# A change to a kernel

A Trainium2 kernel in raw Bass. Each change is traced through the code before it is run; then its result is given, and at the end why.

## The inputs

From the reference program:

~~~python
kernel_name = 'mk_xattn_seq_d1_seqx_r2_0bd140'
~~~

The reference program's inputs, by name, type and shape:

~~~text
x: float32 [16, 512, 512]
ctx_1024: float32 [16, 512, 512]
mask_BxSxS2_ik1: int32 [16, 512, 512]
L0_xattn_Wq: float32 [512, 512]
L0_xattn_bq: float32 [512]
L0_xattn_Wk: float32 [512, 512]
L0_xattn_bk: float32 [512]
L0_xattn_Wv: float32 [512, 512]
L0_xattn_bv: float32 [512]
L0_xattn_Wo: float32 [512, 512]
L0_xattn_bo: float32 [512]
L0_xattn_ln_g: float32 [512]
L0_xattn_ln_b: float32 [512]
~~~

## The kernel

This version passes the check below. Parts that the changes do not touch are left out, as marked.

~~~python
from contextlib import ExitStack
import concourse.bass as bass
from concourse import mybir
FP32 = mybir.dt.float32
FP32R = mybir.dt.float32r
BF16 = mybir.dt.bfloat16
INT32 = mybir.dt.int32
ALU = mybir.AluOpType
ACT = mybir.ActivationFunctionType
AX = mybir.AxisListType
NB = 16
L = 512
H = 512
P = 128
NH = 16
D = H // NH
HG = P // D
NG = NH // HG
NC = L // P
NK = H // P
EPS = 1e-5
SCALE = float(D) ** -0.5
MASKED = float(2 ** 60)
ROOT = float(2 ** 30)
LOWEST = -3.0e38
FULL = 16
UPS = NG * NC
UNITS = NB * UPS
GROUPS = NB * NG
LOOK = 6
START = -15
END = UNITS + 2
LAST = GROUPS - 1
SS, PS, CS, VS, WS = 3, 3, 4, 4, 2
MADE = 2 * NG
AWAKE = {-12: 9, -10: 4, -9: 4, -8: 4, -7: 4, -6: 4}
KEPT = 4
STACKED = 3 * FULL
ROWS_IN = 2 * FULL
class Plan:
    SLOT = {0: ("V", 0, 3), 1: ("O", -1, 0), 2: ("O", -1, 1), 3: ("O", -1, 2), 4: ("Q", 1, 0),
# ... lines 42 to 44 left out
    FIRST_SLOT = {4: ("O", -1, 3), 5: ("K", 1, 0), 6: ("Q", 1, 0)}
    FIRST_CASTS = {-15: ((0, 0), (0, 1)), -14: ((0, 2), (0, 3)), -13: ((1, 0), (1, 1)),
                   -12: ((1, 2), (1, 3))}
    CASTS = {15: ((1, 0), (1, 1)), 0: ((1, 2), (1, 3)), 3: ((0, 0), (0, 1)),
             4: ((0, 2), (0, 3))}
    SPLITS = {0: ((1, 0), (1, 1)), 1: ((1, 2), (1, 3)), 4: ((0, 0), (0, 1), (0, 2), (0, 3))}
    BY_VECTOR = (8, 9, 10)
    MASKS = {13: 0, 14: 1, 15: 2, 1: 3}
    MAKE = {-7: ("K", 0, 2), -6: ("Q", 0, 2), -5: ("Q", 0, 3), -4: ("K", 0, 3)}
    LOADED = (4, 3, 4, 5)
    BIASED = (None, None, 2, 1)
    NORMED, SCALED = (7, 7, 8, 6), (8, 10, 9, 7)
    def __init__(self):
        self.at, self.no, self.qk, self.v, self.o, self.unit = {}, {}, {}, {}, {}, {}
        self.qk_list = []
        for y in range(START, END):
# ... lines 61 to 67 left out
            self.no[tile] = len(self.no)
            if kind in "QK":
                self.qk[tile] = len(self.qk_list)
                self.qk_list.append(tile)
            else:
# ... lines 73 to 83 left out
    def score(self, y, h):
        a = y + LOOK
        return ("A", a // NC, a % NC, h) if 0 <= a < UNITS else None
    def sums(self, y):
        g, k = divmod(y - 4, NC)
        return ("S", g) if k == 0 and 0 <= g < GROUPS else None
    def stack_group(self, y):
        g, k = divmod(y + 8, NC)
        return g if k == 0 and 0 <= g < GROUPS else None
    def mask(self, y):
        s, kc = (y + 3) // UPS, self.MASKS.get(y % UPS)
        return ("M", s, kc) if kc is not None and 0 <= s < NB else None
    def casts(self, y, when):
        if y in self.FIRST_CASTS:
            return [(0, use, t) for use, t in self.FIRST_CASTS[y]]
        seq = y // UPS + (2 if y % UPS > 8 else 1)
        return [(seq, use, t) for use, t in when.get(y % UPS, ())] if 0 < seq < NB else []
    def by_vector(self, tile):
        y = self.unit[tile]
        return y > 0 and y % UPS in self.BY_VECTOR
    def rows_ahead(self, y, leads):
        return [self.at[y + lead] for n, lead in enumerate(leads)
                if lead and self.at.get(y + lead, "-")[0] == "O" and self.at[y + lead][2] == n]
    def rows_due(self, y, lags):
        return [self.at[y - lag] for n, lag in enumerate(lags)
                if self.at.get(y - lag, "-")[0] == "O" and self.at[y - lag][2] == n]
    def split_group(self, y):
        g, k = divmod(y - 5, NC)
        return g if k == 0 and 0 <= g < LAST and g % NG else None
    def first_group(self, y):
        g, k = divmod(y, UPS)
        return NG * g if k == 8 and 0 <= g < NB else None
    def max_group(self, y):
        g, k = divmod(y + 2, NC)
        return g if k == 0 and 0 <= g < GROUPS else None
    def tile(self, y):
        return self.at.get(y)
    def before(self, tile):
        same = [y for t, y in self.unit.items() if y < self.unit[tile]
                and (t in self.second_bank) == (tile in self.second_bank)]
        return self.at[max(same)] if same else None
PLAN = Plan()
def deviations(n):
    seq, at = divmod(n, NC)
    return 2 * seq + (at + 1 if seq == NB - 1 else 1 + at // 3)
def cast_no(seq, use, t):
    return 2 * NK * seq + NK * (1 - use if seq else use) + t
def xattn_program(nc, x, xT, cT, mask, WqT, WkT, WvT, WoT, bq, bk, bv, bo, ln_g, ln_b, out):
    w_scratch = nc.dram_tensor("w_scratch", (2 * NG, P, 2, NK, P), FP32, kind="Internal").ap()
    stack_scratch = nc.dram_tensor("stack_scratch", (2, KEPT, 2, P, L), FP32, kind="Internal").ap()
    max_scratch = nc.dram_tensor("max_scratch", (2, HG, 2, HG, NC, D), FP32, kind="Internal").ap()
    with ExitStack() as ctx:
        def sb(name, shape, dt=FP32):
            return ctx.enter_context(nc.sbuf_tensor(name, shape, dt))
        def banks(name, n):
            return ctx.enter_context(nc.psum_tensor(name, [P, n, L], FP32))
        with ExitStack() as landed:
            def land(name, shape):
                return landed.enter_context(nc.sbuf_tensor(name, shape, FP32))
            c_raw, x_raw = land("c_raw", [P, NK, L]), land("x_raw", [P, NK, L])
            wo_raw = land("wo_raw", [P, NK, H])
            mask_raw = land("mask_raw", [P, CS, L]), land("mask_raw2", [P, CS, L])
            bv_all = mask_raw[1][:, 1].rearrange("p (g c) -> p g c", g=NG)
        c_lo, x_lo = sb("c_lo", [P, NK, L], FP32R), sb("x_lo", [P, NK, L], FP32R)
        wo_lo = sb("wo_lo", [P, NK, H], FP32R)
        ctx_hi, ctx_lo = sb("ctx_hi", [P, CS, L], FP32R), sb("ctx_lo", [P, CS, L], FP32R)
        qk_lo = sb("qk_lo", [P, L], FP32R)
        wv_hi, wv_lo = sb("wv_hi", [P, NK, H], FP32R), sb("wv_lo", [P, NK, H], FP32R)
        w_tile = sb("w_tile", [P, WS, 2, NK, P], FP32R)
        wo_hi = sb("wo_hi", [P, NK, H], FP32R)
        c_hi, x_hi = sb("c_hi", [P, NK, L], FP32R), sb("x_hi", [P, NK, L], FP32R)
        q_stack = sb("q_stack", [P, SS * HG, L], FP32R)
        k_stack = sb("k_stack", [P, SS * HG, L], FP32R)
        qk_hi = sb("qk_hi", [P, L], FP32R)
        maxes = sb("maxes", [P, 2, HG, NC])
        max_parts = sb("max_parts", [P, 2, HG, NC], FP32R)
        max_turns = sb("max_turns", [P, D])
        v = sb("v", [P, VS, H])
        bias = sb("bias", [P, NC, L], BF16)
        biasT = sb("biasT", [P, NC, L], BF16)
        probs = sb("probs", [P, PS, HG, L])
        total = sb("total", [P, HG, L])
        rows = sb("rows", [P, NC, L])
        bo_all = sb("bo_all", [P, H])
        g_all, b_all = sb("g_all", [P, H]), sb("b_all", [P, H])
        recipT = sb("recipT", [P, NK, P])
        ident_bf = sb("ident_bf", [P, P], BF16)
        ones = sb("ones", [P, D])
        bq_s, bk_s, bv_s = sb("bq_s", [P, NG]), sb("bk_s", [P, NG]), sb("bv_s", [P, NG])
        recip = sb("recip", [P, L // D])
        stats = sb("stats", [P, NC, 6])
        moments = sb("moments", [P, NC, 2])
        rstd = sb("rstd", [P, NC])
        shift = sb("shift", [P, NC])
        masked_t, warm = sb("masked_t", [P, 1]), sb("warm", [P, 1])
        eps_t, half_t = sb("eps_t", [P, NC]), sb("half_t", [P, NC])
        exp_banks = banks("exp_banks", HG)
        ring = banks("ring", 2)
        ctx_bank = banks("ctx_bank", 1)
        proj_bank = banks("proj_bank", 1)
        def sem(name):
            return ctx.enter_context(nc.semaphore(name))
        wv_loaded, wk_loaded, wq_loaded, wo_loaded = (
            sem("wv_loaded"), sem("wk_loaded"), sem("wq_loaded"), sem("wo_loaded"))
        qk_bias_loaded, consts_loaded = sem("qk_bias_loaded"), sem("consts_loaded")
        consts_made = sem("consts_made")
        wq_scaled, bq_scaled = sem("wq_scaled"), sem("bq_scaled")
        first_hi, first_lo = sem("first_hi"), sem("first_lo")
        wk_split, wq_split, wv_split = sem("wk_split"), sem("wq_split"), sem("wv_split")
        banks_written, table_loaded = sem("banks_written"), sem("table_loaded")
        bv_wide = sem("bv_wide")
        bv_wo = sem("bv_wo")
        bo_ready = sem("bo_ready")
        wk_scratch, wq_scratch = sem("wk_scratch"), sem("wq_scratch")
        seeded = sem("seeded")
        scored = sem("scored")
        exps = sem("exps")
        ctx_mm = sem("ctx_mm")
        ring_filled = sem("ring_filled")
        ring_free = sem("ring_free")
        proj_done = sem("proj_done")
        hi_out, lo_out, v_out, o_out = sem("hi_out"), sem("lo_out"), sem("v_out"), sem("o_out")
        adds = sem("adds")
        sums_recip = sem("sums_recip")
        recip_wide = sem("recip_wide")
        normed = sem("normed")
        max_rounded, max_split, max_turned = sem("max_rounded"), sem("max_split"), sem("max_turned")
        max_stored = sem("max_stored")
        max_loaded = [sem(f"max_loaded{n}") for n in range(SS)]
        halves_kept, minus_ones = sem("halves_kept"), sem("minus_ones")
        q_stacked = [sem(f"q_stacked{n}") for n in range(SS)]
        k_stacked = [sem(f"k_stacked{n}") for n in range(SS)]
        tail_done, tail_biased = sem("tail_done"), sem("tail_biased")
        mask_scaled, o_biased = sem("mask_scaled"), sem("o_biased")
        w_loaded = [[sem(f"w_loaded{n}_{part}") for part in range(2)] for n in range(WS)]
        in_loaded = [[sem(f"{k}_loaded{n}") for n in range(NC)] for k in ("c", "x", "mask")]
        wo_split, row_biased = sem("wo_split"), sem("row_biased")
        ctx_rounded, ctx_split = sem("ctx_rounded"), sem("ctx_split")
        rows_loaded = [sem(f"rows_loaded{n}") for n in range(NC)]
        rows_stored = [sem(f"rows_stored{n}") for n in range(NC)]
        hi_split, lo_split, bias_ready = sem("hi_split"), sem("lo_split"), sem("bias_ready")
        row_stats, row_moments = sem("row_stats"), sem("row_moments")
        eps_added, rstd_ready = sem("eps_added"), sem("rstd_ready")
        mean_scaled, shift_ready = sem("mean_scaled"), sem("shift_ready")
        row_normed, row_scaled, row_done = sem("row_normed"), sem("row_scaled"), sem("row_done")
        def landing(use, t):
            if use < 2:
                return (c_raw, x_raw)[use][:, t]
            return mask_raw[t % 2][:, 2 + t // 2].bitcast(INT32)
        wk_raw = probs[:, 0].rearrange("p t (n c) -> p t n c", n=NG)
        wq_raw = probs[:, 1].rearrange("p t (n c) -> p t n c", n=NG)
        def by_tile(t):
            return t.rearrange("p n (t c) -> p t n c", t=NK).bitcast(FP32R)
        def make_weights(eng, ops, tile):
            i = PLAN.qk[tile]
            src = (wq_raw if tile[0] == "Q" else wk_raw)[:, :, tile[2]]
            if i >= WS:
                eng.wait_ge(proj_done, PLAN.no[PLAN.qk_list[i - WS]] + 1)
            if i:
                eng.wait_ge(first_lo, i)
            ops.tensor_copy(w_tile[:, i % WS, 0], src).then_inc(first_hi, 1)
            eng.wait_ge(first_hi, i + 1)
            ops.tensor_tensor(w_tile[:, i % WS, 1], src, w_tile[:, i % WS, 0].bitcast(FP32),
                              ALU.subtract).then_inc(first_lo, 1)
        def last_bank(n):
            other = 1 - PLAN.ring["S", LAST] % 2
            return (proj_bank[:, 0], ring[:, other], exp_banks[:, 2], exp_banks[:, 3])[n]
        def bank(tile):
            return (ctx_bank if tile in PLAN.second_bank else proj_bank)[:, 0]
        block = ctx.enter_context(nc.Block())
        @block.sync
        def _(sp):
            def load_weight(w, dst, done):
                sp.dma_start(dst, w.rearrange("(t p) n -> p t n", p=P)).then_inc(done, FULL)
            def load_input(seq, use, tiles=range(NC)):
                if use == 0 and seq:
                    sp.wait_ge(proj_done, PLAN.no["V", seq - 1, NC - 1] + 1)
                elif use == 1 and seq:
                    sp.wait_ge(proj_done, PLAN.no["Q", seq - 1, NG - 1] + 1)
                elif seq >= 2:
                    sp.wait_ge(proj_done, PLAN.no["O", seq - 2, NC - 1] + 1)
                elif seq:
                    sp.wait_ge(wk_scratch, 2 * FULL)
                for t in tiles:
                    sp.dma_start(landing(use, t),
                                 (cT, xT, mask)[use][seq, t * P:(t + 1) * P, :]).then_inc(
                                     in_loaded[use][t], FULL)
            def scratch(w, parts, split, done):
                sp.wait_ge(split, 2)
                for part in range(2):
                    sp.dma_start(w_scratch[w * NG:(w + 1) * NG, :, part].rearrange("n p t c -> p n (t c)"),
                                 parts[part]).then_inc(done, FULL)
            def load_weights(tile):
                i = PLAN.qk[tile]
                if i < MADE:
                    return
                sp.wait_ge(proj_done, PLAN.no[PLAN.qk_list[i - WS]] + 1)
                sp.wait_ge(wk_scratch if tile[0] == "K" else wq_scratch, 2 * FULL)
                w = (0 if tile[0] == "K" else NG) + tile[2]
                for part in range(2):
                    sp.dma_start(w_tile[:, i % WS, part].bitcast(FP32), w_scratch[w, :, part]).then_inc(
                        w_loaded[i % WS][part], FULL)
            def load_row(tile):
                n = PLAN.o[tile]
                if n >= NC:
                    sp.wait_ge(rows_stored[n % NC], FULL * (n // NC))
                else:
                    sp.wait_ge(wq_scratch, 2 * FULL)
                sp.dma_start(rows[:, n % NC], x[tile[1], tile[2] * P:(tile[2] + 1) * P, :]).then_inc(
                    rows_loaded[n % NC], FULL)
            def store_row(tile):
                n = PLAN.o[tile]
                sp.wait_ge(row_done, n + 1)
                sp.dma_start(out[tile[1], tile[2] * P:(tile[2] + 1) * P, :], rows[:, n % NC]
                             ).then_inc(rows_stored[n % NC], FULL)
            load_weight(WkT, probs[:, 0], wk_loaded)
            load_input(0, 0)
            load_weight(WqT, probs[:, 1], wq_loaded)
            load_input(0, 1)
            for dst, src in ((bk_s, bk), (bq_s, bq)):
                sp.dma_start(dst[:, :], src).then_inc(qk_bias_loaded, FULL)
            load_weight(WvT, probs[:, 2], wv_loaded)
            load_input(0, 2)
            def keep_halves(tile):
                g, i = tile[1] * NG + tile[2], PLAN.qk[tile]
                done = (q_stacked if tile[0] == "Q" else k_stacked)
                if g >= KEPT:
                    sp.wait_ge(done[(g - KEPT) % SS], STACKED * ((g - KEPT) // SS + 1))
                kept = stack_scratch[0 if tile[0] == "Q" else 1, g % KEPT]
                sp.wait_ge(hi_out, i + 1)
                sp.dma_start(kept[0], qk_hi[:, :].bitcast(FP32)).then_inc(halves_kept, FULL)
                sp.wait_ge(lo_out, i + 1)
                sp.dma_start(kept[1], qk_lo[:, :].bitcast(FP32)).then_inc(halves_kept, FULL)
            def stack(kind, g):
                if g >= SS:
                    sp.wait_ge(scored, 2 * NC * (g - SS + 1))
                sp.wait_ge(halves_kept, 2 * FULL * (PLAN.qk[kind, g // NG, g % NG] + 1))
                dst, done = (q_stack, q_stacked) if kind == "Q" else (k_stack, k_stacked)
                kept = stack_scratch[0 if kind == "Q" else 1, g % KEPT]
                for part, src in enumerate((0, 1, 0) if kind == "Q" else (0, 0, 1)):
                    sp.dma_start(
                        dst[part * D:(part + 1) * D, g % SS * HG:(g % SS + 1) * HG, :].bitcast(FP32),
                        kept[src].rearrange("(h d) n -> d h n", d=D)).then_inc(done[g % SS], FULL)
            def store_maxes(g):
                sp.wait_ge(max_turned, g + 1)
                if g >= 2:
                    sp.wait_ge(max_loaded[(g - 2) % SS], ROWS_IN * ((g - 2) // SS + 1))
                if g >= SS:
                    sp.wait_ge(scored, 2 * NC * (g - SS + 1))
                sp.dma_start(max_scratch[g % 2].rearrange("b a h c i -> (b a h c) i"),
                             max_turns[:, :]).then_inc(max_stored, FULL)
            def load_maxes(g):
                sp.wait_ge(max_stored, FULL * (g + 1))
                for part in range(2):
                    row = q_stack[3 * D + part:3 * D + part + 1, g % SS * HG:(g % SS + 1) * HG, :]
                    sp.dma_start(
                        row.bitcast(FP32).rearrange("p h (c b i) -> p (h c) b i", c=NC, b=HG),
                        max_scratch[g % 2, :, part:part + 1].rearrange("b a h c i -> a (h c) b i")
                    ).then_inc(max_loaded[g % SS], FULL)
            for y in range(START, END):
                if PLAN.stack_group(y) and y >= 0:
                    stack("Q", PLAN.stack_group(y))
                if PLAN.max_group(y) is not None:
                    store_maxes(PLAN.max_group(y))
                tile = PLAN.tile(y + 1)
                if tile and tile[0] in "QK":
                    load_weights(tile)
                tile = PLAN.tile(y - 1)
                if tile and tile[0] in "QK":
                    keep_halves(tile)
                    if PLAN.qk[tile] < 2:
                        stack(tile[0], 0)
                if PLAN.stack_group(y) and y < 0:
                    stack("Q", PLAN.stack_group(y))
                if PLAN.max_group(y) is not None:
                    load_maxes(PLAN.max_group(y))
                seq, at = y // UPS + 1, y % UPS
                if at == 7 and 0 < seq < NB:
                    load_input(seq, 2, (0, 1))
                if PLAN.stack_group(y + 1):
                    stack("K", PLAN.stack_group(y + 1))
                if y == -1:
                    scratch(1, (total[:, :, :], rows[:, :, :]), wq_split, wq_scratch)
                if y == 2:
                    scratch(0, (ctx_hi[:, :].bitcast(FP32), ctx_lo[:, :].bitcast(FP32)), wk_split,
                            wk_scratch)
                if at == 8 and 0 < seq < NB:
                    load_input(seq, 2, (2, 3))
                for tile in PLAN.rows_ahead(y, PLAN.LOADED):
                    load_row(tile)
                if at == 1 and 0 < seq < NB:
                    load_input(seq, 0)
                if at == 13 and 0 < seq < NB - 1 or y == -2:
                    load_input(seq + 1, 1)
                if y == 3:
                    load_weight(WoT, wo_raw[:, :, :], wo_loaded)
                    for dst, src in ((bv_s, bv), (bo_all, bo), (g_all, ln_g), (b_all, ln_b)):
                        sp.dma_start(dst[:, :], src).then_inc(consts_loaded, FULL)
                for tile in PLAN.rows_due(y - 1, PLAN.SCALED):
                    store_row(tile)
                if y == UNITS - 2:
                    for n in range(NC - 1):
                        load_row(("O", NB - 1, n))
            load_row(("O", NB - 1, NC - 1))
            for n in range(NC):
                store_row(("O", NB - 1, n))
            for n in range(NC):
                sp.wait_ge(rows_stored[n], FULL * NB)
        @block.gpsimd
        def _(pool):
            ident = total[:, 0, 0:P]
            nc.gpsimd.memset(ident, 0.0).then_inc(consts_made, 1)
            nc.gpsimd.memset(eps_t[:, :], EPS).then_inc(consts_made, 1)
            nc.gpsimd.memset(half_t[:, :], -0.5).then_inc(consts_made, 1)
            nc.gpsimd.memset(ones[:, :], 1.0).then_inc(consts_made, 1)
            nc.gpsimd.memset(masked_t[:, :], MASKED).then_inc(consts_made, 1)
            pool.wait_ge(consts_made, 5)
            nc.gpsimd.affine_select(out=ident, in_=ident, compare_op=ALU.not_equal,
                                    fill=1.0, base=0, pattern=[[-1, P]],
# ... lines 403 to 406 left out
            def split_lo(seq, use, t):
                hi, lo = ((c_hi, c_lo), (x_hi, x_lo))[use]
                pool.wait_ge(hi_split, cast_no(seq, use, t) + 1)
                nc.gpsimd.tensor_tensor(lo[:, t], landing(use, t), hi[:, t].bitcast(FP32),
                                        ALU.subtract).then_inc(lo_split, 1)
            def add_bias(tile):
                n = PLAN.o[tile]
                pool.wait_ge(bo_ready, 1)
                pool.wait_ge(rows_loaded[n % NC], FULL * (n // NC + 1))
                nc.gpsimd.tensor_tensor(rows[:, n % NC], rows[:, n % NC], bo_all[:, :],
                                        ALU.add).then_inc(row_biased, 1)
# ... lines 418 to 431 left out
            def add_half(g, wave):
                u = g * NC + 3
                heads = slice(2 - 2 * wave, 4 - 2 * wave)
                pool.wait_ge(exps, 2 * u + wave + 1)
                pool.wait_ge(adds, 4 * g + 2)
                nc.gpsimd.tensor_tensor(total[:, heads], total[:, heads], probs[:, u % PS, heads],
                                        ALU.add).then_inc(adds, 1)
            def split_max(g):
                pool.wait_ge(ring_free, PLAN.ring["A", g, NC - 1, HG - 1] + 1)
                if g >= 1:
                    pool.wait_ge(max_turned, g)
                nc.gpsimd.tensor_copy(max_parts[:, 0], maxes[:, g % 2]).then_inc(max_rounded, 1)
                pool.wait_ge(max_rounded, g + 1)
                nc.gpsimd.tensor_tensor(max_parts[:, 1], maxes[:, g % 2],
                                        max_parts[:, 0].bitcast(FP32),
                                        ALU.subtract).then_inc(max_split, 1)
# ... lines 448 to 465 left out
            def split_ctx(g):
                pool.wait_ge(ctx_rounded, g + 1)
                nc.gpsimd.tensor_tensor(ctx_lo[:, g % CS],
                                        recipT[:, :, :].rearrange("p a q -> p (a q)"),
                                        ctx_hi[:, g % CS].bitcast(FP32),
                                        ALU.subtract).then_inc(ctx_split, 1)
            def scale_row(tile):
                n = PLAN.o[tile]
                pool.wait_ge(row_normed, n + 1)
                if n == 0:
                    pool.wait_ge(consts_loaded, 4 * FULL)
                nc.gpsimd.tensor_tensor(rows[:, n % NC], rows[:, n % NC], g_all[:, :],
                                        ALU.mult).then_inc(row_scaled, 1)
                pool.wait_ge(row_scaled, n + 1)
                nc.gpsimd.tensor_tensor(rows[:, n % NC], rows[:, n % NC], b_all[:, :],
                                        ALU.add).then_inc(row_done, 1)
            def low_weights(src, hi, lo, done):
                pool.wait_ge(done, 1)
                nc.gpsimd.tensor_tensor(lo, src, hi.bitcast(FP32), ALU.subtract).then_inc(done, 1)
# ... lines 485 to 528 left out
        def _(act):
            def seed(u, wave):
                s, kc = u // UPS, u % NC
                if u % UPS < NC:
                    act.wait_ge(ring_free, PLAN.ring["M", s, kc] + 1)
                if u >= 1:
                    act.wait_ge(exps, 2 * u - 1 + wave)
                else:
                    act.wait_ge(banks_written, 1)
                nc.scalar.copy(exp_banks[:, 2 - 2 * wave:4 - 2 * wave, :],
                               biasT[:, kc:kc + 1, :].to_broadcast([P, 2, L])).then_inc(seeded, 1)
            def convert_mask(s, c):
                words = landing(2, c).bitcast(FP32)
                act.wait_ge(in_loaded[2][c], FULL * (s + 1))
                nc.scalar.activation(words, words.bitcast(INT32), ACT.Square,
                                     scale=ROOT).then_inc(mask_scaled, 1)
                act.wait_ge(mask_scaled, s * NC + c + 1)
                if s >= 1:
                    act.wait_ge(ring_free, PLAN.ring["A", s * NG - 1, c, HG - 1] + 1)
                    act.wait_ge(ring_filled, PLAN.ring["M", s - 1, NC - 1] + 1)
                nc.scalar.activation(bias[:, c], words, ACT.Relu, bias=masked_t[:, 0:1],
                                     scale=-1.0).then_inc(bias_ready, 1)
            def exp(u, wave):
                act.wait_ge(scored, 2 * u + wave + 1)
                if u < PS and wave == 0:
                    act.wait_ge((wk_split, wq_split, wv_split)[u], 2)
                    act.wait_ge(first_lo, MADE)
                if u >= PS and wave == 0:
                    g, kc = divmod(u - PS, NC)
                    act.wait_ge(ctx_mm, u - PS + (2 if g == LAST else 1))
                    if g == LAST:
                        pass
                    elif kc == NC - 1:
                        act.wait_ge(adds, 4 * g + 4)
                    else:
                        act.wait_ge(adds, 4 * g + max(kc, 1))
                nc.scalar.activation(probs[:, u % PS, 2 - 2 * wave:4 - 2 * wave, :],
                                     exp_banks[:, 2 - 2 * wave:4 - 2 * wave, :],
                                     ACT.Exp).then_inc(exps, 1)
            def evacuate(tile):
                kind, seq, n = tile
                act.wait_ge(proj_done, PLAN.no[tile] + 1)
                if kind == "V":
                    m = seq * NC + n
                    if m >= VS:
                        s, kc = divmod(m - VS, NC)
                        act.wait_ge(ctx_mm, s * UPS + 3 * NC + kc + 1)
                    nc.scalar.copy(v[:, m % VS], bank(tile)).then_inc(v_out, 1)
                else:
                    b_ = bq_s if kind == "Q" else bk_s
                    i = PLAN.qk[tile]
                    if i:
                        act.wait_ge(halves_kept, 2 * FULL * i)
                    if i < 2:
                        act.wait_ge(*((bq_scaled, 1) if kind == "Q" else (qk_bias_loaded, 2 * FULL)))
                    nc.scalar.activation(qk_hi[:, :], bank(tile), ACT.Identity,
                                         bias=b_[:, n:n + 1]).then_inc(hi_out, 1)
            def normalise_row(tile):
                n = PLAN.o[tile]
                act.wait_ge(shift_ready, deviations(n))
                nc.scalar.activation(rows[:, n % NC], rows[:, n % NC], ACT.Identity,
                                     bias=shift[:, n % NC:n % NC + 1],
                                     scale=rstd[:, n % NC:n % NC + 1]).then_inc(row_normed, 1)
            def round_ctx(g):
                act.wait_ge(normed, g + 1)
                if g < CS:
                    act.wait_ge(wk_scratch, 2 * FULL)
                else:
                    act.wait_ge(proj_done, PLAN.no["O", g // NG - 1, NC - 1] + 1)
                if g == 1:
                    act.wait_ge(bv_wo, 1)
                if g % NG >= 2:
                    act.wait_ge(bias_ready, NC * min(g // NG + 2, NB))
                nc.scalar.copy(ctx_hi[:, g % CS],
                               recipT[:, :, :].rearrange("p a q -> p (a q)")).then_inc(ctx_rounded, 1)
            def cast(seq, use, t):
                act.wait_ge(in_loaded[use][t], FULL * (seq + 1))
                if seq:
                    act.wait_ge(proj_done, PLAN.no[("V", "Q")[use], seq - 1, NC - 1] + 1)
                nc.scalar.copy((c_hi, x_hi)[use][:, t], landing(use, t)).then_inc(hi_split, 1)
            act.wait_ge(consts_made, 5)
            nc.scalar.copy(warm[:, :], eps_t[:, 0:1]).then_inc(table_loaded, 1)
            for y in range(START, END):
                for wave in range(2):
                    if 0 <= y < UNITS:
                        exp(y, wave)
                    if 0 <= y + 1 < UNITS:
                        seed(y + 1, wave)
                    tile = PLAN.tile(y - 1)
                    if wave == 0 and tile and tile[0] != "O" and not PLAN.by_vector(tile):
                        evacuate(tile)
                    if wave == 0 and PLAN.split_group(y) is not None:
                        round_ctx(PLAN.split_group(y))
                    if wave and PLAN.first_group(y + 1) is not None:
                        round_ctx(PLAN.first_group(y + 1))
                if y == -4:
                    act.wait_ge(wq_scaled, 1)
                    act.wait_ge(consts_made, 7)
                    nc.scalar.copy(by_tile(total[:, :, :]), wq_raw).then_inc(wq_split, 1)
# ... lines 628 to 642 left out
        def _(dve):
            def split(src, hi, lo, done):
                nc.vector.tensor_copy(hi, src).then_inc(done, 1)
                dve.wait_ge(done, 1)
                nc.vector.tensor_tensor(lo, src, hi.bitcast(FP32), ALU.subtract).then_inc(done, 1)
            nc.vector.memset(k_stack[3 * D:3 * D + 2, :, :].bitcast(FP32),
                             -1.0).then_inc(minus_ones, 1)
            dve.wait_ge(wk_loaded, FULL)
            make_weights(dve, nc.vector, ("K", 0, 0))
# ... lines 652 to 659 left out
            def prologue(y):
# ... lines 661 to 667 left out
                if y == 5:
                    dve.wait_ge(consts_loaded, 4 * FULL)
                    dve.wait_ge(wk_scratch, 2 * FULL)
                    nc.vector.tensor_copy(bv_all[:, :, :], bv_s[:, :].unsqueeze(2).to_broadcast(
                        [P, NG, P])).then_inc(bv_wide, 1)
                if y == 7:
                    dve.wait_ge(bv_wo, 1)
                    nc.vector.tensor_tensor(bo_all[:, :], proj_bank[:, 0], bo_all[:, :],
                                            ALU.add).then_inc(bo_ready, 1)
            def row_max(y, h):
                item = PLAN.score(y, h)
                if not item:
                    return
                _, g, c, _ = item
                n = PLAN.ring[item]
                dve.wait_ge(ring_filled, n + 1)
                if g % NG == 0:
                    dve.wait_ge(bias_ready, g // NG * NC + c + 1)
                if g >= 2 and c == 0 and h == 0:
                    dve.wait_ge(max_split, g - 1)
                nc.vector.tensor_tensor_reduce(
                    out=ring[:, n % 2], in0=ring[:, n % 2], in1=bias[:, c], scale=1.0,
                    scalar=LOWEST, op0=ALU.subtract, op1=ALU.max,
                    accum_out=maxes[:, g % 2, h, c:c + 1]).then_inc(ring_free, 1)
            def turn_max(g):
                dve.wait_ge(max_split, g + 1)
                if g >= 1:
                    dve.wait_ge(max_stored, FULL * g)
                nc.vector.transpose(max_turns[:, :], max_parts[:, :, :, :].rearrange(
                    "p a h c -> p (a h c)").bitcast(FP32)).then_inc(max_turned, 1)
            def bias_output(tile):
                m = PLAN.o[tile]
                dve.wait_ge(proj_done, PLAN.no[tile] + 1)
                nc.vector.tensor_tensor(proj_bank[:, 0], proj_bank[:, 0], bo_all[:, :],
                                        ALU.add).then_inc(o_biased, 1)
            def finish_tile(tile):
                kind, seq, n = tile
                b_ = (bq_s if kind == "Q" else bk_s)[:, n:n + 1]
                if kind == "O":
                    m = PLAN.o[tile]
                    if n < 2:
                        dve.wait_ge(o_biased, 2 * seq + n + 1)
                        dve.wait_ge(rows_loaded[n], FULL * (seq + 1))
                    else:
                        dve.wait_ge(proj_done, PLAN.no[tile] + 1)
                        dve.wait_ge(row_biased, 2 * seq + n - 1)
                    nc.vector.tensor_tensor(rows[:, n], proj_bank[:, 0], rows[:, n],
                                            ALU.add).then_inc(o_out, 1)
                    return
                if kind == "V":
                    return
                i = PLAN.qk[tile]
                if PLAN.by_vector(tile):
                    dve.wait_ge(proj_done, PLAN.no[tile] + 1)
                    dve.wait_ge(halves_kept, 2 * FULL * i)
                    nc.vector.tensor_scalar(qk_hi[:, :], proj_bank[:, 0], b_, None,
                                            ALU.add).then_inc(hi_out, 1)
                dve.wait_ge(hi_out, i + 1)
                nc.vector.scalar_tensor_tensor(
                    out=qk_lo[:, :], in0=bank(tile), scalar=b_, in1=qk_hi[:, :].bitcast(FP32),
                    op0=ALU.add, op1=ALU.subtract).then_inc(lo_out, 1)
            def turn_sums(g):
                n = PLAN.ring["S", g]
                dve.wait_ge(ring_filled, n + 1)
                if g >= 1:
                    dve.wait_ge(ctx_split, g)
                nc.vector.transpose(recipT[:, :, :].rearrange("p a q -> p (a q)"),
                                    ring[:, n % 2]).then_inc(ring_free, 1)
            def invert_sums(g):
                dve.wait_ge(ring_free, PLAN.ring["S", g] + 1)
                nc.vector.reciprocal(recip[:, :], recipT[:, :, :].rearrange(
                    "p a (b i) -> p (a b) i", i=D)[:, :, 0]).then_inc(sums_recip, 1)
            def widen_recip(g):
                dve.wait_ge(sums_recip, g + 1)
                nc.vector.transpose(
                    recipT[:, :, :].rearrange("p a (b i) -> p (a b) i", i=D),
                    recip[:, :].unsqueeze(2).to_broadcast([P, L // D, D])).then_inc(recip_wide, 1)
            def normalise_ctx(g):
                dve.wait_ge(recip_wide, g + 1)
                recip_all = recipT[:, :, :].rearrange("p a q -> p (a q)")
                nc.vector.tensor_tensor(recip_all, ctx_bank[:, 0], recip_all,
                                        ALU.mult).then_inc(normed, 1)
            def split_last_ctx():
                dve.wait_ge(normed, GROUPS)
                normed_ctx = recipT[:, :, :].rearrange("p a q -> p (a q)")
                nc.vector.tensor_copy(ctx_hi[:, LAST % CS], normed_ctx).then_inc(ctx_rounded, 1)
                dve.wait_ge(ctx_rounded, GROUPS)
                nc.vector.tensor_tensor(ctx_lo[:, LAST % CS], normed_ctx,
                                        ctx_hi[:, LAST % CS].bitcast(FP32),
                                        ALU.subtract).then_inc(ctx_split, 1)
            def copy_mask(s, kc):
                n = PLAN.ring["M", s, kc]
                dve.wait_ge(ring_filled, n + 1)
                if s >= 1:
                    dve.wait_ge(seeded, 2 * (s * UPS - NC + kc) + 2)
                nc.vector.tensor_copy(biasT[:, kc], ring[:, n % 2]).then_inc(ring_free, 1)
            def row_statistics(tile):
                n = PLAN.o[tile]
                dve.wait_ge(o_out, n + 1)
                nc.vector.bn_stats(stats[:, n % NC], rows[:, n % NC]).then_inc(row_stats, 1)
            def row_aggregate(tile):
                n = PLAN.o[tile]
                dve.wait_ge(row_stats, n + 1)
                if n >= NC:
                    dve.wait_ge(shift_ready, deviations(n - NC))
                nc.vector.bn_aggr(moments[:, n % NC], stats[:, n % NC]).then_inc(row_moments, 1)
            for y in range(START, END):
# ... lines 775 to 779 left out
                tile = PLAN.tile(y - 1)
# ... lines 781 to 803 left out
                tile = PLAN.tile(y - 2)
                if tile and tile[0] == "O":
                    row_aggregate(tile)
            def finish_last(n):
                tile, m = ("O", NB - 1, n), PLAN.o["O", NB - 1, n]
                dve.wait_ge(tail_done, n + 1)
                dve.wait_ge(tail_biased, n + 1)
                nc.vector.tensor_tensor(rows[:, n], last_bank(n), rows[:, n],
                                        ALU.add).then_inc(o_out, 1)
                row_statistics(tile)
                row_aggregate(tile)
            def centre_last(n):
                m = PLAN.o["O", NB - 1, n]
                dve.wait_ge(row_moments, m + 1)
                nc.vector.scalar_tensor_tensor(
                    out=rows[:, n], in0=rows[:, n], scalar=moments[:, n, 0:1], in1=g_all[:, :],
                    op0=ALU.subtract, op1=ALU.mult).then_inc(row_scaled, 1)
            def scale_last(n):
                m = PLAN.o["O", NB - 1, n]
                dve.wait_ge(row_scaled, m + 1)
                dve.wait_ge(rstd_ready, deviations(m))
                nc.vector.scalar_tensor_tensor(
                    out=rows[:, n], in0=rows[:, n], scalar=rstd[:, n:n + 1], in1=b_all[:, :],
                    op0=ALU.mult, op1=ALU.add).then_inc(row_done, 1)
# ... lines 828 to 834 left out
        def _(pe):
            pe.wait_ge(consts_made, 7)
            def keep_awake(count):
                pe.wait_ge(hi_split, 1)
                for b in range(count):
                    mm = nc.tensor.matmul(exp_banks[:, b % HG], c_hi[:, 0, 0:P], c_hi[:, 0],
                                          start=True, stop=True)
                return mm
            def output_bias():
                pe.wait_ge(v_out, NC)
                pe.wait_ge(wo_loaded, FULL)
                pe.wait_ge(bv_wide, 1)
                pe.wait_ge(lo_out, PLAN.qk["K", 1, 0] + 1)
                for t in range(NK):
                    mm = nc.tensor.matmul(proj_bank[:, 0], bv_all[:, t], wo_raw[:, t],
                                          start=t == 0, stop=t == NK - 1)
                mm.then_inc(bv_wo, 1)
# ... lines 852 to 866 left out
            def shifted_scores(u, wave):
# ... lines 868 to 870 left out
                if kc == 0 and wave == 0:
                    pe.wait_ge(max_loaded[g % SS], ROWS_IN * (g // SS + 1))
                    if g == 0:
                        pe.wait_ge(minus_ones, 1)
                pe.wait_ge(seeded, 2 * u + wave + 1)
                for h in (2 - 2 * wave, 3 - 2 * wave):
# ... lines 877 to 882 left out
            def context(u):
                g, kc = divmod(u, NC)
                m = g // NG * NC + kc
                pe.wait_ge(exps, 2 * u + 2)
                if kc == 0:
                    pe.wait_ge(*((normed, g) if g else (v_out, PLAN.v[PLAN.second_bank[-1]] + 1)))
                if g % NG == 0:
                    pe.wait_ge(v_out, m + 1)
                for h in range(HG):
                    col = (g % NG * HG + h) * D
                    mm = nc.tensor.matmul(ctx_bank[h * D:(h + 1) * D, 0], v[:, m % VS, col:col + D],
                                          probs[:, u % PS, h], start=kc == 0, stop=kc == NC - 1)
                mm.then_inc(ctx_mm, 1)
            def sum_last(u):
                n = PLAN.ring["S", LAST]
                if u % NC == 0:
                    pe.wait_ge(ring_free, n - 1)
                for h in range(HG):
                    mm = nc.tensor.matmul(ring[h * D:(h + 1) * D, n % 2], ones[:, :],
                                          probs[:, u % PS, h], start=u % NC == 0,
                                          stop=u % NC == NC - 1)
                if u % NC == NC - 1:
                    mm.then_inc(ring_filled, 1)
            def sum_probs(g):
                n = PLAN.ring["S", g]
                pe.wait_ge(adds, 4 * g + 4)
                pe.wait_ge(ring_free, n - 1)
                for h in range(HG):
                    mm = nc.tensor.matmul(ring[h * D:(h + 1) * D, n % 2], ones[:, :], total[:, h],
                                          start=True, stop=True)
                mm.then_inc(ring_filled, 1)
            def turn_mask(s, kc):
                n = PLAN.ring["M", s, kc]
                pe.wait_ge(bias_ready, (s + 1) * NC)
                pe.wait_ge(ring_free, n - 1)
                for c in range(NC):
                    mm = nc.tensor.matmul(ring[:, n % 2, c * P:(c + 1) * P],
                                          bias[:, c, kc * P:(kc + 1) * P], ident_bf[:, :],
                                          start=True, stop=True)
                mm.then_inc(ring_filled, 1)
            def output_parts(seq, n, t):
                at, cols = (seq * NG + t) % CS, slice(n * P, (n + 1) * P)
                return [(ctx_hi[:, at, cols], wo_hi[:, t]), (ctx_lo[:, at, cols], wo_hi[:, t]),
                        (ctx_hi[:, at, cols], wo_lo[:, t])]
            def weight_here(tile, part):
                i = PLAN.qk[tile]
                pe.wait_ge(w_loaded[i % WS][part], FULL * ((i - MADE) // WS + 1))
            def projection(tile, half):
                kind, seq, n = tile
                cols = slice(n * P, (n + 1) * P)
                if half == 0:
                    b = PLAN.before(tile)
                    if b:
                        if b[0] in "QK":
                            pe.wait_ge(lo_out, PLAN.qk[b] + 1)
                        else:
                            pe.wait_ge(v_out if b[0] == "V" else o_out,
                                       (PLAN.v if b[0] == "V" else PLAN.o)[b] + 1)
                    if kind in "QK":
                        i = PLAN.qk[tile]
                        if i < MADE:
                            pe.wait_ge(first_lo, i + 1)
# ... lines 945 to 948 left out
                    if kind == "O":
                        pe.wait_ge(ctx_split, seq * NG + 2)
                        if seq == 0:
                            pe.wait_ge(wo_split, 2)
# ... lines 953 to 958 left out
                elif kind == "O":
                    pe.wait_ge(ctx_split, (seq + 1) * NG)
                elif n == 0 and kind in "QK":
                    pe.wait_ge(lo_split, cast_no(seq, kind == "Q", NK - 1) + 1)
                elif kind in "QK" and PLAN.qk[tile] >= MADE:
                    weight_here(tile, 1)
                parts = []
                for t in range(NK):
# ... lines 967 to 971 left out
                    else:
                        hi, lo = (x_hi, x_lo) if kind == "Q" else (c_hi, c_lo)
                        wh, wl = w_tile[:, i_of(tile), 0, t], w_tile[:, i_of(tile), 1, t]
                        parts += [(wh, hi[:, t]), (wl, hi[:, t]), (wh, lo[:, t])]
                if kind in "QK":
                    last = 2 if n == 0 else 1
                    parts = [p for m, p in enumerate(parts) if m % 3 != last] + parts[last::3]
                middle = len(parts) // 2 - len(parts) // 12
                for m in range(*((0, middle) if half == 0 else (middle, len(parts)))):
                    a, b = parts[m]
                    mm = nc.tensor.matmul(bank(tile), a, b, start=m == 0,
                                          stop=m == len(parts) - 1)
                if half:
                    mm.then_inc(proj_done, 1)
            def i_of(tile):
                return PLAN.qk[tile] % WS
            def last_output(n, t):
                if n == 0 and t == 0:
# ... lines 990 to 1002 left out
            for y in range(START, END):
                if y < -LOOK and PLAN.tile(y - 1):
                    projection(PLAN.tile(y - 1), 1)
# ... lines 1006 to 1012 left out
                if y >= -LOOK and PLAN.tile(y - 1):
                    projection(PLAN.tile(y - 1), 1)
# ... lines 1015 to 1025 left out
                if PLAN.tile(y):
                    projection(PLAN.tile(y), 0)
# ... lines 1028 to 1039 left out
def kernel(x, ctx_1024, mask_BxSxS2_ik1, L0_xattn_Wq, L0_xattn_bq, L0_xattn_Wk, L0_xattn_bk,
# ... lines 1041 to 1044 left out
    def a(t):
        return np.asarray(t)
    def columns(t):
        return np.ascontiguousarray(a(t).reshape(NG, P).T)
    def everywhere(t):
        return np.ascontiguousarray(np.broadcast_to(a(t), (P, H)))
# ... lines 1051 to 1067 left out
    aps = [nc.dram_tensor(n, t.shape, mybir.dt.from_np(t.dtype), kind="ExternalInput").ap()
           for n, t in ins.items()]
    aps.append(nc.dram_tensor("out_dram", (NB, L, H), FP32, kind="ExternalOutput").ap())
# ... lines 1071 to 1074 left out
~~~

## The check

Each version is built for the chip and then run in the instruction-level simulator with its race detector on. The run must end, and the outputs must be finite and agree with the reference within bounds. A version can fail by a data race, a semaphore race, a deadlock, NaN or inf, wrong values, a read of memory that it has not written, or a refusal by the build. The simulator fills memory that was never written with NaN and refuses most reads of bytes that still belong to an earlier tile.

## Change 1, to the kernel above

~~~diff
--- before.py
+++ after.py
@@ -147,7 +147,7 @@
         c_lo, x_lo = sb("c_lo", [P, NK, L], FP32R), sb("x_lo", [P, NK, L], FP32R)
         wo_lo = sb("wo_lo", [P, NK, H], FP32R)
         ctx_hi, ctx_lo = sb("ctx_hi", [P, CS, L], FP32R), sb("ctx_lo", [P, CS, L], FP32R)
-        qk_lo = sb("qk_lo", [P, L], FP32R)
+        qk_lo = sb("qk_lo", [P, 2, L], FP32R)
         wv_hi, wv_lo = sb("wv_hi", [P, NK, H], FP32R), sb("wv_lo", [P, NK, H], FP32R)
         w_tile = sb("w_tile", [P, WS, 2, NK, P], FP32R)
         wo_hi = sb("wo_hi", [P, NK, H], FP32R)
@@ -210,7 +210,8 @@
         max_rounded, max_split, max_turned = sem("max_rounded"), sem("max_split"), sem("max_turned")
         max_stored = sem("max_stored")
         max_loaded = [sem(f"max_loaded{n}") for n in range(SS)]
-        halves_kept, minus_ones = sem("halves_kept"), sem("minus_ones")
+        hi_kept, lo_kept = sem("hi_kept"), sem("lo_kept")
+        minus_ones = sem("minus_ones")
         q_stacked = [sem(f"q_stacked{n}") for n in range(SS)]
         k_stacked = [sem(f"k_stacked{n}") for n in range(SS)]
         tail_done, tail_biased = sem("tail_done"), sem("tail_biased")
@@ -273,16 +274,15 @@
                 for part in range(2):
                     sp.dma_start(w_scratch[w * NG:(w + 1) * NG, :, part].rearrange("n p t c -> p n (t c)"),
                                  parts[part]).then_inc(done, FULL)
-            def load_weights(tile):
+            def load_weights(tile, part):
                 i = PLAN.qk[tile]
                 if i < MADE:
                     return
                 sp.wait_ge(proj_done, PLAN.no[PLAN.qk_list[i - WS]] + 1)
                 sp.wait_ge(wk_scratch if tile[0] == "K" else wq_scratch, 2 * FULL)
                 w = (0 if tile[0] == "K" else NG) + tile[2]
-                for part in range(2):
-                    sp.dma_start(w_tile[:, i % WS, part].bitcast(FP32), w_scratch[w, :, part]).then_inc(
-                        w_loaded[i % WS][part], FULL)
+                sp.dma_start(w_tile[:, i % WS, part].bitcast(FP32), w_scratch[w, :, part]).then_inc(
+                    w_loaded[i % WS][part], FULL)
             def load_row(tile):
                 n = PLAN.o[tile]
                 if n >= NC:
@@ -311,13 +311,14 @@
                     sp.wait_ge(done[(g - KEPT) % SS], STACKED * ((g - KEPT) // SS + 1))
                 kept = stack_scratch[0 if tile[0] == "Q" else 1, g % KEPT]
                 sp.wait_ge(hi_out, i + 1)
-                sp.dma_start(kept[0], qk_hi[:, :].bitcast(FP32)).then_inc(halves_kept, FULL)
+                sp.dma_start(kept[0], qk_hi[:, :].bitcast(FP32)).then_inc(hi_kept, FULL)
                 sp.wait_ge(lo_out, i + 1)
-                sp.dma_start(kept[1], qk_lo[:, :].bitcast(FP32)).then_inc(halves_kept, FULL)
+                sp.dma_start(kept[1], qk_lo[:, i % 2].bitcast(FP32)).then_inc(lo_kept, FULL)
             def stack(kind, g):
                 if g >= SS:
                     sp.wait_ge(scored, 2 * NC * (g - SS + 1))
-                sp.wait_ge(halves_kept, 2 * FULL * (PLAN.qk[kind, g // NG, g % NG] + 1))
+                sp.wait_ge(hi_kept, FULL * (PLAN.qk[kind, g // NG, g % NG] + 1))
+                sp.wait_ge(lo_kept, FULL * (PLAN.qk[kind, g // NG, g % NG] + 1))
                 dst, done = (q_stack, q_stacked) if kind == "Q" else (k_stack, k_stacked)
                 kept = stack_scratch[0 if kind == "Q" else 1, g % KEPT]
                 for part, src in enumerate((0, 1, 0) if kind == "Q" else (0, 0, 1)):
@@ -347,12 +348,15 @@
                     store_maxes(PLAN.max_group(y))
                 tile = PLAN.tile(y + 1)
                 if tile and tile[0] in "QK":
-                    load_weights(tile)
+                    load_weights(tile, 0)
                 tile = PLAN.tile(y - 1)
                 if tile and tile[0] in "QK":
                     keep_halves(tile)
                     if PLAN.qk[tile] < 2:
                         stack(tile[0], 0)
+                tile = PLAN.tile(y + 1)
+                if tile and tile[0] in "QK":
+                    load_weights(tile, 1)
                 if PLAN.stack_group(y) and y < 0:
                     stack("Q", PLAN.stack_group(y))
                 if PLAN.max_group(y) is not None:
@@ -578,7 +582,7 @@
                     b_ = bq_s if kind == "Q" else bk_s
                     i = PLAN.qk[tile]
                     if i:
-                        act.wait_ge(halves_kept, 2 * FULL * i)
+                        act.wait_ge(hi_kept, FULL * i)
                     if i < 2:
                         act.wait_ge(*((bq_scaled, 1) if kind == "Q" else (qk_bias_loaded, 2 * FULL)))
                     nc.scalar.activation(qk_hi[:, :], bank(tile), ACT.Identity,
@@ -719,12 +723,14 @@
                 i = PLAN.qk[tile]
                 if PLAN.by_vector(tile):
                     dve.wait_ge(proj_done, PLAN.no[tile] + 1)
-                    dve.wait_ge(halves_kept, 2 * FULL * i)
+                    dve.wait_ge(hi_kept, FULL * i)
                     nc.vector.tensor_scalar(qk_hi[:, :], proj_bank[:, 0], b_, None,
                                             ALU.add).then_inc(hi_out, 1)
                 dve.wait_ge(hi_out, i + 1)
+                if i >= 2:
+                    dve.wait_ge(lo_kept, FULL * (i - 1))
                 nc.vector.scalar_tensor_tensor(
-                    out=qk_lo[:, :], in0=bank(tile), scalar=b_, in1=qk_hi[:, :].bitcast(FP32),
+                    out=qk_lo[:, i % 2], in0=bank(tile), scalar=b_, in1=qk_hi[:, :].bitcast(FP32),
                     op0=ALU.add, op1=ALU.subtract).then_inc(lo_out, 1)
             def turn_sums(g):
                 n = PLAN.ring["S", g]
~~~

### Trace

1. Hunks in order.
- `qk_lo` goes from `[P, L]` to `[P, 2, L]`, adding 2 KiB per partition.
- `halves_kept` is replaced by `hi_kept` and `lo_kept`.
- `load_weights` takes a `part` and issues one DMA, with both waits kept.
- `keep_halves` sends hi under `hi_kept`, and sends `qk_lo[:, i % 2]` under `lo_kept`.
- `stack` waits for both new counts.
- In SP's loop, part 1 of the weights is issued after `keep_halves`.
- ACT `evacuate` waits `hi_kept, FULL * i`.
- DVE `finish_tile` waits `hi_kept` before its own hi write, waits `lo_kept, FULL * (i - 1)` for i >= 2, and writes `qk_lo[:, i % 2]`.

2. Space. The landed tensors are 5 x 8 KiB, and the next five names (`c_lo`, `x_lo`, `wo_lo`, `ctx_hi`, `ctx_lo`) have the same 8 KiB sizes in the same order. `qk_lo` follows them, so its growth does not move that overlay.
KiB per partition: 40 + qk_lo 4 + wv 16 + w_tile 8 + wo_hi 8 + c_hi/x_hi 16 + stacks 48 + qk_hi 2 + v 8 + bias/biasT 8 + probs 24 + total 8 + rows 8 + bo/g/b 6 + recipT 2 = 206, which is 210944 bytes. The small tensors are 384 (maxes, parts, turns) + 256 + 128 + 48 + 64 + 96 + 32 + 32 + 8 + 32 = 1080. The total is 212024 against about 208 KiB = 212992. Rounding the small ones to 32 bytes adds 168 and still fits. The margin is thin, since the Trainium skill's SBUF page gives the usable size only as approximately 208 KiB.

3. Operands. `qk_lo[:, i % 2]` is `[P, L]` FP32R in SBUF, with the same shape and dtype as before for the DVE output and the DMA source. DVE writes each slot under the same index that SP reads. One semaphore is added.

4. Weight reordering. Could SP block on itself? For a tile at y+1 with i >= 8, part 1 waits for the projection of i-2, which sits at y-1 or earlier. `keep_halves(tile(y - 1))` waits for `lo_out` of that same tile or a later one, already needed before. The PE uses part 1 only in half 1 through `weight_here(tile, 1)`, executed at y+2. No cycle appears. `w_loaded[i % WS][part]` still has one DMA per round: round i+2 waits for `proj_done` of i, and that projection waited for the part.

5. `hi_kept`. Can two hi DMAs be in flight? The DMA for i waits `hi_out, i + 1`. That write waited `hi_kept >= 16*i`, so DMAs 0..i-1 have fully landed. For i=1 the wait is 16, for i=9 it is 144, for i=127 it is 2032. Every threshold can be met only by the intended DMAs.

6. `qk_hi` reuse. It has a second reader, DVE's `in1=qk_hi[:, :].bitcast(FP32)` for tile i-1. The old wait `2 * FULL * i` covered it, because the lo DMA followed `lo_out`. The new wait covers only the hi DMA, issued before SP waits `lo_out`. Is another order left? `evacuate` waits `proj_done`, and the projection's half 0 waits for `PLAN.before(tile)`. In one bank that chain works: a Q/K predecessor gives `lo_out`; an O predecessor gives `o_out`, issued by DVE after the earlier lo; a V predecessor passes through PE, which had waited `lo_out`. So steady state holds.

7. In the prologue, `before` looks only at tiles of the same bank. If tile i-1 is in `ctx_bank` and tile i in `proj_bank`, nothing printed orders DVE's read of `qk_hi` before ACT's write. The lo instruction reads `in0=bank(tile)`, which hints that Q/K tiles use both banks. The contents of `second_bank` are in the omitted `__init__`, so this stays a possible data race.

8. `lo_kept`. Can two lo DMAs be in flight? The DMA for i waits `lo_out, i + 1`. Before writing, DVE waited `lo_kept >= 16*(i - 1)`, meaning only DMAs 0..i-2. DMA i-1 is not covered. `hi_kept >= 16*i` covers the hi DMA of i-1, issued before the lo DMA of i-1, so it says nothing about the latter.

9. First trips. For i=0 and i=1, SP calls `stack(tile[0], 0)` right after `keep_halves`, which waits 16 and 32, so those are isolated. For i=2, DVE waits 16 and DMA 2 is issued. For i=3, DVE waits 32, satisfied without DMA 2, and DMA 3 is issued. For i=4, DVE waits 48 before overwriting slot 0, the source of DMA 2. If no stack wait falls between DMAs 2 and 3, the two can be in flight together. The prologue positions of tiles 2 and 3 are omitted, so a later place is checked next.

10. A later trip. `SLOT` puts Q(1,0) at y=4 and K(1,0) at y=5. Let i=8 be Q(1,0) and i=9 be K(1,0), since the first sequence has eight Q/K tiles. SP keeps i=8 at y=5 and i=9 at y=6; in its loop `keep_halves` precedes `stack("K", ...)`. `stack_group(8)` is 16/4 = 4, so the K stack of group 4 comes at y=7 with `lo_kept >= 16*10 = 160`. By then DMA 9 has been issued, while its DVE write waited only 16*8 = 128. Is any wait for 144 met earlier? At y=6, `stack_group(7)` gives remainder 3 and `stack_group(6)` remainder 2, so no stack runs there. PE waits `lo_out` of K(1,0), which is the write of `qk_lo` and not the landing of its DMA. None makes DMA 9 wait for DMA 8.

11. Does the shared SP queue order them? No. The Trainium skill's DMA page says completion is not FIFO per issuing engine, and that with two DMAs in flight on one semaphore a wait for the earlier one can pass on early increments of the later one. Here DMA 8 and DMA 9 can be in flight together on `lo_kept`.

12. Last trips. For i=127 DVE waits 16*126 = 2016, with DMA 126 possibly unfinished when DMA 127 is issued. Counts suffice, so there is no hang. On ordinary timing the projection between two tiles is long enough for the values to come out right.

13. Weighing. Space, operands, weight reordering and `hi_kept` close. The `qk_hi` read is a possible data race that depends on unprinted bank assignments. The shared `lo_kept` with two DMAs outstanding follows entirely from printed waits and recurs through the run. The forecast is a semaphore race on `lo_kept`, with the `qk_hi` data race second.

Verdict before the run: it fails with a semaphore race (chance of passing: 7 in 100).

### Result

The version failed with a data race.

~~~text
RaceCondition: Single-core race (core 0)
WRITE(qk_hi) without proper synchronization with prior op READ(qk_hi) which is DVE instruction #8, but this WRITE is only synchronized with DVE instructions through #7.
Prior Instruction I-9512 : DVE TensorScalarPtr wait:S[hi_out]>=1 out=[dt.float32r@qk_lo_set:[[1024, 128], [1, 512]]] in=[dt.float32@proj_bank_set:[[512, 128], [1, 512]], dt.float32@bk_s_set:[[4, 128], [1, 1]], dt.float32@qk_hi_set:[[512, 128], [1, 512]]] op0=AluOpType.add reverse0=False op1=AluOpType.subtract reverse1=False apply_transpose=False is_tensor_scalar_addr=False is_scalar_tensor_tensor=True is_tensor_tensor_scan=False negate_second_output=False  update:S[lo_out]++1
Current Instruction I-5291 : ACT Activation wait:S[bq_scaled]>=1 out=[dt.float32r@qk_hi_set:[[512, 128], [1, 512]]] in=[dt.float32@ctx_bank_set:[[512, 128], [1, 512]], dt.float32@bq_s_set:[[4, 128], [1, 1]], 1, 0] func=ActivationFunctionType.Identity  update:S[hi_out]++1
~~~

## Trying a fix

Step 7: ACT's I-5291 for Q(0,0), reading `ctx_bank`, overwrites `qk_hi` unordered after I-9512, DVE instruction #8. `evacuate` needs `lo_out >= i`; the `by_vector` write gets it too. Steps 8 to 11: `lo_kept` gets one semaphore per slot, which keeps both `qk_lo` slots in use.

~~~diff
--- before.py
+++ after.py
@@ -211,5 +211,5 @@
         max_stored = sem("max_stored")
         max_loaded = [sem(f"max_loaded{n}") for n in range(SS)]
-        hi_kept, lo_kept = sem("hi_kept"), sem("lo_kept")
+        hi_kept, lo_kept = sem("hi_kept"), [sem(f"lo_kept{n}") for n in range(2)]
         minus_ones = sem("minus_ones")
         q_stacked = [sem(f"q_stacked{n}") for n in range(SS)]
@@ -314,10 +314,11 @@
                 sp.dma_start(kept[0], qk_hi[:, :].bitcast(FP32)).then_inc(hi_kept, FULL)
                 sp.wait_ge(lo_out, i + 1)
-                sp.dma_start(kept[1], qk_lo[:, i % 2].bitcast(FP32)).then_inc(lo_kept, FULL)
+                sp.dma_start(kept[1], qk_lo[:, i % 2].bitcast(FP32)).then_inc(lo_kept[i % 2], FULL)
             def stack(kind, g):
                 if g >= SS:
                     sp.wait_ge(scored, 2 * NC * (g - SS + 1))
                 sp.wait_ge(hi_kept, FULL * (PLAN.qk[kind, g // NG, g % NG] + 1))
-                sp.wait_ge(lo_kept, FULL * (PLAN.qk[kind, g // NG, g % NG] + 1))
+                i = PLAN.qk[kind, g // NG, g % NG]
+                sp.wait_ge(lo_kept[i % 2], FULL * (i // 2 + 1))
                 dst, done = (q_stack, q_stacked) if kind == "Q" else (k_stack, k_stacked)
                 kept = stack_scratch[0 if kind == "Q" else 1, g % KEPT]
@@ -584,4 +585,5 @@
                     if i:
                         act.wait_ge(hi_kept, FULL * i)
+                        act.wait_ge(lo_out, i)
                     if i < 2:
                         act.wait_ge(*((bq_scaled, 1) if kind == "Q" else (qk_bias_loaded, 2 * FULL)))
@@ -725,9 +727,10 @@
                     dve.wait_ge(proj_done, PLAN.no[tile] + 1)
                     dve.wait_ge(hi_kept, FULL * i)
+                    dve.wait_ge(lo_out, i)
                     nc.vector.tensor_scalar(qk_hi[:, :], proj_bank[:, 0], b_, None,
                                             ALU.add).then_inc(hi_out, 1)
                 dve.wait_ge(hi_out, i + 1)
                 if i >= 2:
-                    dve.wait_ge(lo_kept, FULL * (i - 1))
+                    dve.wait_ge(lo_kept[i % 2], FULL * (i // 2))
                 nc.vector.scalar_tensor_tensor(
                     out=qk_lo[:, i % 2], in0=bank(tile), scalar=b_, in1=qk_hi[:, :].bitcast(FP32),
~~~

The wait for `lo_out` orders each new `qk_hi` after its last DVE reader and is weaker than the old `halves_kept` wait, so it adds no cycle. DMA i on `lo_kept[i % 2]` starts only after the slot's earlier DMAs landed, giving counts `i // 2` before the write and `i // 2 + 1` for `stack`. One more semaphore is used and no more SBUF. The early stop may hide a fault in the later weight loads, a moderate risk. Chance of passing: 83 in 100.

The patched version passed the check.

The pass bears out the `lo_out` wait in `evacuate` for the reported race. The patch cures it and keeps the weight reordering, both slots and the overlap of the next hi write with the lo DMA; ACT again waits for DVE's previous subtract. The `by_vector` wait and the split of `lo_kept` were not tested alone, and the patched version was not run on a chip. No later weight fault showed.

## Why change 1 failed

A write must be ordered after every earlier reader of the bytes it replaces. Before the change one wait did that: `halves_kept, 2 * FULL * i` included the lo DMA, issued only after `lo_out`. The hi DMA alone precedes that wait.

A chip would be exposed too: two independent engines are left unordered on the same bytes, and the Trainium skill's page "Trainium Architecture — The Big Picture" calls unsynchronised concurrent access to the same memory a real hazard. If ACT wins, DVE subtracts the wrong high half. How often that would happen was not measured.

The trace in hindsight. Step 7 found the mechanism and then step 13 ranked it second, as depending on bank assignments. The printed code hinted strongly: `in0=bank(tile)` for Q/K tiles, and `context` waits `PLAN.v[PLAN.second_bank[-1]] + 1` before the context bank is used, so early tiles occupy it. The first two tiles were never traced for the reuse of `qk_hi`; step 9 followed them for `lo_kept` alone. The printed code leaves the banks of both tiles open, and the message gives them. Step 6 ended with "steady state holds", true only along a same-bank chain.

On `lo_kept`, step 8's gap is real: DMA i can be issued with DMA i-1 still in flight. The patched version removes the shared count; whether the checker would have reported it is not shown, since the run stopped on the data race first.

Step 4 was wrong that the PE uses part 1 of the weights only in half 1: for n == 0, `last = 2` keeps the `wl` products early, and half 0 runs five of the twelve parts, `wl` among them. The step's conclusion of no cycle stands with the passing run. Step 2's space total likewise stands against a build that reached simulation.

To carry over. When one completion count covering two transfers is split, list every reader of the buffer that the old count covered, and check each new wait against each one, starting with the first tiles and with neighbours in different PSUM banks.
